# A change to a kernel

A Trainium2 kernel in raw Bass. Each change is traced through the code before it is run; then its result is given, and at the end why.

## The inputs

The reference program's inputs, by name, type and shape:

~~~text
L0_attn_hidden_states: float32 [2, 512, 512]
L0_attn_in_proj_w: float32 [18560, 512]
L0_attn_conv_w: float32 [10240, 1, 4]
L0_attn_conv_b: float32 [10240]
L0_attn_dt_bias: float32 [128]
L0_attn_D: float32 [128]
L0_attn_norm_w: float32 [8192]
L0_attn_out_proj_w: float32 [512, 8192]
L0_ffn_W_q: int32 [512, 512]
L0_ffn_scales: float32 [512, 8]
L0_ffn_zeros: float32 [512, 8]
L0_ffn_mask: int32 [512, 512]
L0_ffn_scale2: float32 [512, 1]
L0_ffn_bias: float32 [512]
L1_attn_Wq: float32 [4096, 512]
L1_attn_Wk: float32 [1024, 512]
L1_attn_Wv: float32 [1024, 512]
L1_attn_Wo: float32 [512, 4096]
L1_ffn_gate_wq: int32 [1376, 512]
L1_ffn_up_wq: int32 [1376, 512]
L1_ffn_down_wq: int32 [512, 1376]
L1_ffn_gate_scale: float32 [1376]
L1_ffn_up_scale: float32 [1376]
L1_ffn_down_scale: float32 [512]
~~~

## The kernel

This version passes the check below. Parts that the changes do not touch are left out, as marked.

~~~python
from collections import namedtuple
from contextlib import ExitStack
import concourse.bass as bass
from concourse import mybir
F32 = mybir.dt.float32
F16 = mybir.dt.float16
BF16 = mybir.dt.bfloat16
I32 = mybir.dt.int32
ALU = mybir.AluOpType
ACT = mybir.ActivationFunctionType
AX = mybir.AxisListType
P = 128
HS = 512
KT = HS // P
NB = 2
T = 512
TOK = NB * T
TT = TOK // P
CH = T // P
NG = 8
# ... lines 21 to 30 left out
def rest(words):
    return words.bitcast(F16)[..., 0::2]
# ... lines 33 to 35 left out
    def sb(self, name, shape, dt=F32, ctx=None):
        return (ctx or self.ctx).enter_context(self.nc.sbuf_tensor(name, shape, dt))
    def sem(self, name):
        return self.ctx.enter_context(self.nc.semaphore(name))
def product(nc, out, lhs, rhs, first, last, skip=False):
    nc.tensor.matmul(out, lhs[0], rhs[0], start=first, stop=False, skip_group_check=skip)
# ... lines 42 to 45 left out
def tile_at(g, m):
    if isinstance(g, int) and not 0 <= 16 * g + m <= LAST_TILE:
        return None
    gg, mm = g + m // 16, m % 16
    return Tile(g * 16 + m, gg, mm // 8, mm % 8, gg * 2 + mm // 8)
def is_last_unit(t):
    return isinstance(t.u, int) and t.u == NG * NB - 1
CONV_X = [0, 1, 2, 4, 5, 7, 8, 9]
CONV_B, CONV_C = 3, 6
def conv_of_slot(s, kind):
    if kind == "x":
        return s.u * 10 + (5 + (s.i if is_last_unit(s) else CONV_X[s.i]))
    return s.u * 10 + (5 + (CONV_B if kind == "B" else CONV_C))
# ... lines 59 to 71 left out
def wait(eng, sem, value):
    if not (isinstance(value, int) and value <= 0):
        eng.wait_ge(sem, value)
class Scan:
    def __init__(self, k, io, aw, ctx):
        self.k, self.nc, self.io = k, k.nc, io
        def sb(name, shape, dt=F32):
            return k.sb(name, shape, dt, ctx)
# ... lines 80 to 83 left out
        self.wo_lo = [sb(f"wolo{i}", [P, HS], F16) for i in range(XT)]
# ... lines 85 to 95 left out
        S = k.sem
# ... lines 97 to 102 left out
        self.step = S("step")
        self.wx_ok, self.wz_ok, self.wo_ok, self.wo_lead = S("wx_ok"), S("wz_ok"), S("wo_ok"), S("wo_lead")
        self.xp_ready, self.tap_done, self.conv_step, self.xc_done = S("xp_ready"), S("tap_done"), S("conv_step"), S("xc_done")
    def hold(self, sp, sem, value):
        sp.wait_ge(sem, value)
        sp.sem_inc(self.step, 1)
    def load_bc(self, sp, g, j):
        sp.dma_start(self.wx[j][:], self.io["w_xbc"][bass.ds(g, 1), j].squeeze(0)).then_inc(self.wbc_in[j], 16)
    def load_wx(self, sp, g, i):
        if not (isinstance(g, int) and g == 0):
# ... lines 113 to 117 left out
    def load_wo(self, sp, g, i):
        if not (isinstance(g, int) and g * XT + i < 2):
# ... lines 120 to 127 left out
    def load_ecs(self, sp, t):
        j = t.i % 4
        if not (isinstance(t.n, int) and t.n < 2):
# ... lines 131 to 151 left out
    def project(self, w, b, bank, sem):
        k, x = self.k, slice(b * T, (b + 1) * T)
        for kt in range(KT):
            mm = product(self.nc, k.bank[bank][:, :], (lead(w[:, kt]), rest(w[:, kt])), (k.xhi[:, kt, x], k.xlo[:, kt, x]),
                         kt == 0, kt == KT - 1)
        mm.then_inc(sem, 1)
    def tap(self, act, q, bank, dst, g, b, j):
        act.wait_ge(self.xp_ready, q + 1)
        self.nc.scalar.activation(dst[:], self.k.bank[bank][:, :], ACT.Identity, scale=self.taps[:, bass.ds(g, 1), b, j, 3:4].squeeze(1),
                                  bias=self.taps[:, bass.ds(g, 1), b, j, 4:5].squeeze(1)).then_inc(self.tap_done, 1)
# ... lines 162 to 172 left out
def setup(k, io, sc):
    nc = k.nc
    with ExitStack() as tmp:
# ... lines 176 to 197 left out
        first = [(0, 0, sc.xcB), (1, 1, sc.xcC[0]), (2, 2, sc.xc[0]), (3, 3, sc.xc[1]), (4, 6, sc.xc[2])]
        def tokens(b):
            return slice(b * T, (b + 1) * T)
        with nc.Block() as block:
# ... lines 202 to 242 left out
            def _(pe):
                pe.wait_ge(dt_in, 16 * 2)
                for b in range(NB):
                    for kt in range(KT):
                        if b == 0:
                            pe.wait_ge(hid_in[kt], 16)
                        elif kt == 0:
# ... lines 250 to 252 left out
                def project(q):
                    tile, bank, _ = first[q]
                    pe.wait_ge(sc.wx_ok, tile + 1)
                    sc.project(sc.wx[tile], 0, bank, sc.xp_ready)
# ... lines 257 to 276 left out
                project(0)
                project(1)
                turn_table(0)
                turn_table(1)
                project(2)
                turn_table(2)
                project(3)
                turn_table(3)
                project(4)
# ... lines 286 to 288 left out
            def _(act):
# ... lines 290 to 295 left out
                def exp_of(b):
                    act.wait_ge(v, 6 * b + NEG)
                    nc.scalar.activation(t1[:, tokens(b)], t1[:, tokens(b)], ACT.Exp).then_inc(a, 1)
                def log_of(b):
                    act.wait_ge(a, 5 * b + EXP)
                    nc.scalar.activation(t1[:, tokens(b)], t1[:, tokens(b)], ACT.Ln, bias=1.0).then_inc(a, 1)
                def decays(b):
                    act.wait_ge(v, 6 * b + CUM)
                    nc.scalar.activation(ecsT[:, tokens(b)], cs[:, tokens(b)], ACT.Exp).then_inc(a, 1)
                    for c in range(CH * b, CH * b + CH):
                        s = slice(c * P, (c + 1) * P)
                        last = nc.scalar.activation(wdecT[:, s], cs[:, s], ACT.Exp, scale=-1.0,
                                                    bias=cs[:, (c + 1) * P - 1:(c + 1) * P])
                    last.then_inc(a, 1)
                    nc.scalar.activation(cdT[:, CH * b:CH * b + CH], cs[:, b * T + P - 1:(b + 1) * T:P], ACT.Exp).then_inc(a, 1)
# ... lines 311 to 315 left out
                def tap(q):
                    tile, bank, dst = first[q]
# ... lines 318 to 339 left out
                for q in range(5):
                    sc.silu(act, q, first[q][2])
            @block.vector
            def _(dve):
# ... lines 344 to 371 left out
                def conv(q):
                    tile, bank, dst = first[q]
# ... lines 374 to 408 left out
class Linear:
    def __init__(self, k, io, sc, free, ctx):
# ... lines 411 to 419 left out
        self.mean16 = k.sb("mean16", [P, P], F16, ctx)
        self.sc_ones = sc.ones
        S = k.sem
# ... lines 423 to 463 left out
    def ones(self, act):
        self.nc.scalar.activation(self.mean16[:], self.sc_ones[:], ACT.Copy, scale=1.0 / P).then_inc(self.ones_ok, 1)
# ... lines 466 to 484 left out
def mixer(k, io, sc, aw):
    nc = k.nc
    with ExitStack() as tmp:
        def sb(name, shape, dt=F32):
            return k.sb(name, shape, dt, tmp)
        E = [sb(f"E{i}", [P, 2, CH, P]) for i in range(4)]
# ... lines 491 to 495 left out
        yhi = [sb(f"yhi{i}", [P, T], F16) for i in range(2)]
        ylo = [sb(f"ylo{i}", [P, T], F16) for i in range(2)]
# ... lines 498 to 504 left out
        S = k.sem
        y_ready, st_ready, xt_ready, z_ready = S("y_ready"), S("st_ready"), S("xt_ready"), S("z_ready")
        out_half, cb_ready, bt_ready, ss_ready = S("out_half"), S("cb_ready"), S("bt_ready"), S("ss_ready")
        clip_done, exp_done, sq_done, hi_done, gz_done, bt_done = S("clip_done"), S("exp_done"), S("sq_done"), S("hi_done"), S("gz_done"), S("bt_done")
# ... lines 509 to 513 left out
        def slots(eng, first, slot):
            first()
# ... lines 516 to 530 left out
        def bank_SS(units, b):
            return Y if isinstance(units, int) and units == NG * NB else k.bank[ring_bank(b, USE_SS)]
        def next_unit(s):
            return None if is_last_unit(s) else Tile(s.u * 8 + 8, s.g + s.b, 1 - s.b, 0, s.u + 1)
        with nc.Block() as block:
            @block.sync
            def _(sp):
                def first():
# ... lines 539 to 587 left out
                def slot(g, m):
                    s = tile_at(g, m)
                    more = not (isinstance(s.g, int) and s.g == NG - 1)
# ... lines 591 to 617 left out
                slots(sp, first, slot)
            @block.tensor
            def _(pe):
# ... lines 621 to 641 left out
                def turn_x(g, m):
                    t = tile_at(g, m)
                    pe.wait_ge(sc.xc_done, conv_of_tile(g, m) + 1)
                    wait(pe, s_step, 3 * t.n)
# ... lines 646 to 648 left out
                def gate(t):
                    pe.wait_ge(sc.wz_ok, t.g * XT + (t.i + 1))
                    wait(pe, y_done, t.n)
                    sc.project(sc.wz[t.i], t.b, 2, z_ready)
# ... lines 653 to 684 left out
                def first():
# ... lines 686 to 711 left out
                def slot(g, m):
# ... lines 713 to 716 left out
                    if s.i == 0 and not (isinstance(s.u, int) and s.u == 0):
# ... lines 718 to 720 left out
                    if t:
                        free_bank(s)
                        pe.wait_ge(sc.wx_ok, t.g * CT + (t.i + 3))
                        sc.project(sc.wx[2 + t.i], t.b, ring_bank(s.b, x_use(s)), sc.xp_ready)
# ... lines 725 to 731 left out
                    if nu and s.i == 2:
                        pe.wait_ge(sc.conv_step, 3 * (conv_of_slot(s, "B") - 2) + 3)
                        pe.wait_ge(sc.wx_ok, nu.g * CT + 1)
                        sc.project(sc.wx[0], nu.b, ring_bank(s.b, USE_B), sc.xp_ready)
                    if nu and s.i == 4:
                        pe.wait_ge(sc.conv_step, 3 * (conv_of_slot(s, "C") - 2) + 3)
                        pe.wait_ge(sc.wx_ok, nu.g * CT + 2)
                        sc.project(sc.wx[1], nu.b, ring_bank(s.b, USE_C), sc.xp_ready)
# ... lines 740 to 746 left out
                slots(pe, first, slot)
# ... lines 748 to 777 left out
            def _(act):
                def decays(t):
                    act.wait_ge(sc.csr_in[t.i % 2], (t.g * 8 + (t.b * 4 + t.i // 2 + 1)) * 16)
                    for h in range(2):
                        for c in range(CH):
                            ins = nc.scalar.activation(E[t.i % 4][:, h, c], sc.csr[t.i % 2][:, h, c * P:(c + 1) * P], ACT.Relu,
                                                       scale=-1.0, bias=head(sc.cst, t, c, h))
                    ins.then_inc(clip_done, 1)
                def exps(t):
                    act.wait_ge(clip_done, t.n + 1)
                    nc.scalar.activation(E[t.i % 4][:], E[t.i % 4][:], ACT.Exp, scale=-1.0).then_inc(exp_done, 1)
# ... lines 789 to 793 left out
                def leading(t):
                    nc.scalar.activation(yhi[t.i % 2][:], u[t.i % 2][:], ACT.Copy, scale=chan(sc.nw, t)).then_inc(hi_done, 1)
# ... lines 796 to 801 left out
                def first():
                    decays(tile_at(0, 0))
                    decays(tile_at(0, 1))
                    exps(tile_at(0, 0))
# ... lines 806 to 808 left out
                def slot(g, m):
                    s = tile_at(g, m)
                    if m % 2 == 0:
                        for d in (1, 2):
                            if tile_at(g, m + d):
                                exps(tile_at(g, m + d))
# ... lines 815 to 819 left out
                    if t:
                        q = conv_of_slot(s, "x")
                        wait(act, y_done, s.n)
# ... lines 823 to 856 left out
                slots(act, first, slot)
# ... lines 858 to 879 left out
            def _(dve):
                def masked(t):
                    dve.wait_ge(exp_done, t.n + 1)
# ... lines 883 to 914 left out
                def add_output(units, b, half):
                    if half == 0:
                        dve.wait_ge(rstd_done, units)
                        dve.wait_ge(sc.resid_in, 16)
                    dve.wait_ge(out_half, units * 16 - (1 - half))
                    for c in (2 * half, 2 * half + 1):
                        add_chunk(b, c)
                def first():
# ... lines 923 to 928 left out
                    masked(tile_at(0, 0))
                    turned_x(tile_at(0, 1))
                def slot(g, m):
                    s, n1, n2, n3 = (tile_at(g, m + d) for d in range(4))
                    nu = next_unit(s)
                    ended = s.i == 0 and not (isinstance(s.u, int) and s.u == 0)
# ... lines 935 to 941 left out
                    if n1:
                        state(n1, 1)
                        state(n1, 2)
                        masked(n1)
                    if ended:
                        mean_square(s.u, s.b)
                    def taps(kind, dst, t, j, behind=(None, None)):
                        q = conv_of_slot(s, kind)
                        bank = ring_bank(s.b, x_use(s) if kind == "x" else USE_B if kind == "B" else USE_C)
# ... lines 951 to 970 left out
                    if ended:
                        for half in range(2):
                            add_output(s.u, 1 - s.b, half)
# ... lines 974 to 994 left out
                slots(dve, first, slot)
# ... lines 996 to 1021 left out
            def _(pool):
# ... lines 1023 to 1032 left out
                def accumulate(t):
# ... lines 1034 to 1037 left out
                    wait(pool, acc_done, t.n)
# ... lines 1039 to 1042 left out
                def first():
# ... lines 1044 to 1046 left out
                def slot(g, m):
                    s, mm = tile_at(g, m), m % 16
                    more = not (isinstance(s.g, int) and s.g == NG - 1)
# ... lines 1050 to 1054 left out
                    if s.i == 0 and not (isinstance(s.u, int) and s.u == 0):
# ... lines 1056 to 1096 left out
                slots(pool, first, slot)
# ... lines 1098 to 1106 left out
class LayerNorm:
    def __init__(self, k, name):
# ... lines 1109 to 1113 left out
        S = k.sem
        self.stats_done, self.aggr_done, self.var_eps = S(name + "stats_done"), S(name + "aggr_done"), S(name + "var_eps")
        self.rstd_done, self.shift_done, self.normed = S(name + "rstd"), S(name + "shift"), S(name + "normed")
        self.turned, self.hi, self.lo = S(name + "turned"), S(name + "hi"), S(name + "lo")
# ... lines 1118 to 1125 left out
    def remainder(self, dve, t, bank, e):
        dve.wait_ge(self.turned, e + 1)
# ... lines 1128 to 1137 left out
        self.nc.gpsimd.tensor_tensor(rstd, rstd, self.k.mhalf[:], ALU.pow).then_inc(self.rstd_done, 1)
        pool.wait_ge(self.rstd_done, e + 1)
        self.nc.gpsimd.tensor_scalar(self.shift[:, one], self.mv[:, e % TT, 0:1], rstd, -1.0,
                                     ALU.mult, ALU.mult).then_inc(self.shift_done, 1)
    def normalise(self, act, t, e):
        act.wait_ge(self.shift_done, e + 1)
        self.nc.scalar.activation(self.k.resid[:, t], self.k.resid[:, t], ACT.Identity, scale=self.rstd[:, e % TT:e % TT + 1],
                                  bias=self.shift[:, e % TT:e % TT + 1]).then_inc(self.normed, 1)
    def leading(self, act, t, bank, e):
        act.wait_ge(self.turned, e + 1)
        self.nc.scalar.copy(self.k.xhi[:, :, t * P:(t + 1) * P],
                            bank[:, :].rearrange("p (i t) -> p i t", t=P)).then_inc(self.hi, 1)
    def turn(self, pe, t, bank, e):
        pe.wait_ge(self.normed, e + 1)
        for i in range(KT):
            mm = self.nc.tensor.transpose(bank[:, i * P:(i + 1) * P], self.k.resid[:, t, i * P:(i + 1) * P], self.k.ident[:])
        mm.then_inc(self.turned, 1)
# ... lines 1155 to 1164 stand in the diff
    def __init__(self, k, io, ctx):
        self.k, self.nc, self.io = k, k.nc, io
        def sb(name, shape, dt=F32):
            return k.sb(name, shape, dt, ctx)
        self.wq, self.wkv = [sb("wq0", [P, KT, HS])], [sb("wkv0", [P, KT, 2 * P])]
        self.cos, self.sin, self.mask = sb("cos", [P, T]), sb("sin", [P, T]), sb("causal", [P, P])
        S = k.sem
        self.tabs_in, self.w_in, self.wo_in = S("tabs_in"), [S(f"aw_in{i}") for i in range(2)], [S(f"awo_in{i}") for i in range(2)]
        self.w_ok = S("aw_ok")
    def other_buffers(self, ctx):
        def sb(name, shape):
            return self.k.sb(name, shape, F32, ctx)
        self.wq.append(sb("wq1", [P, KT, HS]))
        self.wkv.append(sb("wkv1", [P, KT, 2 * P]))
        self.wo = [sb(f"awo{i}", [P, QH, HS]) for i in range(2)]
    def load_kv(self, sp, g, s):
# ... lines 1181 to 1191 left out
    def split(self, s, i):
        w = self.wkv[s][:] if i == 0 else (self.wq if i < 3 else self.wo)[s][:, 0:2] if i % 2 else (self.wq if i < 3 else self.wo)[s][:, 2:4]
        self.nc.gpsimd.tensor_tensor(rest(w), w, lead(w), ALU.subtract).then_inc(self.w_ok, 1)
# ... lines 1195 to 1198 left out
        pool.wait_ge(self.w_in[0], 32)
        self.split(0, 1)
        self.split(0, 2)
    def split_first_wo(self, pool):
        pool.wait_ge(self.wo_in[0], 16)
        self.split(0, 3)
        self.split(0, 4)
def attention(k, io, aw):
    nc = k.nc
    with ExitStack() as tmp:
        def sb(name, shape, dt=F32):
            return k.sb(name, shape, dt, tmp)
        wq, wkv, wo = aw.wq, aw.wkv, aw.wo
        cos, sin = aw.cos, aw.sin
        tabs_in, w_in, wo_in, w_ok = aw.tabs_in, aw.w_in, aw.wo_in, aw.w_ok
        kT = sb("kT", [P, T])
# ... lines 1215 to 1243 stand in the diff
            return (g, 1) if b == 0 else (g + 1, 0)
        def later(g, b, h, d):
            if h + d < QH:
                return g, b, h + d
            return None if is_last(g, b) else (*unit_after(g, b), h + d - QH)
        def ring_uses(g, b, h):
            uses = [("q", later(g, b, h, 3))] if later(g, b, h, 3) else []
            if h == 1 and not is_last(g, b):
                uses += [("k", unit_after(g, b)), ("v", unit_after(g, b))]
            if not (isinstance(g, int) and g == 0 and b == 0):
                uses += [("o", h)]
# ... lines 1255 to 1270 stand in the diff
                body(s, s, 0)
            with eng.Fori(1, NG // 2 - 1) as p:
                for s in range(2):
                    body(p * 2 + s, s, p)
            for s in range(2):
                body(NG - 2 + s, s, NG // 2 - 1)
        with nc.Block() as block:
            @block.sync
            def _(sp):
# ... lines 1280 to 1289 stand in the diff
                turn(0, 0)
                def body(g, s, p):
                    for b in range(NB):
                        for h in range(QH):
                            n = item(g, b, h)
                            if later(g, b, h, 1):
                                turn(n + 1, h + 1)
                            if isinstance(g, int) and g < 2:
                                load_swiglu(k, io, sp, n)
                            if b == 0 and h == QH - 1 and not (isinstance(g, int) and g in (0, NG - 1)):
                                sp.wait_ge(proj_ready, ring(g, 0, QH - 1, 1)[0] + 1)
                                aw.load_wo(sp, g + 1, 1 - s)
                            if b == 1 and h == 0 and not (isinstance(g, int) and g >= NG - 2):
                                sp.wait_ge(proj_ready, ring(g, 1, 0, 0)[0] + 1)
                                aw.load(sp, g + 2, s)
                pairs(sp, body)
            @block.tensor
            def _(pe):
                def project(kind, bank, s, b, h):
                    x = slice(b * T, (b + 1) * T)
                    if kind in "qk":
                        for kt in range(KT):
                            w = wq[s][:, kt, h * P:(h + 1) * P] if kind == "q" else wkv[s][:, kt, 0:P]
                            mm = product(nc, bank[:, :], (lead(w), rest(w)), (k.xhi[:, kt, x], k.xlo[:, kt, x]),
                                         kt == 0, kt == KT - 1)
                    else:
                        for t in range(CH):
                            x = slice(b * T + t * P, b * T + (t + 1) * P)
                            for kt in range(KT):
                                w = wkv[s][:, kt, P:2 * P]
# ... lines 1320 to 1344 stand in the diff
                        x = slice(t * P, (t + 1) * P)
                        w = wo[s][:, h]
                        mm = product(nc, bank[:, :], (ohi[b][:, h, x], olo[b][:, h, x]), (lead(w), rest(w)),
                                     h == 0, h == QH - 1)
                    mm.then_inc(proj_ready, 1)
                pe.wait_ge(w_ok, 1)
                for i, (kind, h) in enumerate((("k", 0), ("v", 0), ("q", 0), ("q", 1), ("q", 2))):
# ... lines 1352 to 1391 stand in the diff
                        ln.turn(pe, 2, k.bank[4], N + 2)
                    if t == 1:
                        pe.wait_ge(ln.lo, N + 1)
                        ln.turn(pe, 3, k.bank[2], N + 3)
                    if t == 3:
                        pe.wait_ge(ln.lo, N + 2)
                        ln.turn(pe, 4, k.bank[3], N + 4)
                pe.wait_ge(ln.lo, N + 3)
                ln.turn(pe, 5, k.bank[4], N + 5)
            @block.scalar
# ... lines 1402 to 1420 stand in the diff
                    nc.scalar.copy(qhi[h % 4][:], qT[h % 2][:]).then_inc(q_hi, 1)
                def leading_k(u, b):
                    act.wait_ge(k_ok, u + 1)
                    nc.scalar.copy(khi[b][:], kT[:]).then_inc(kv_hi, 1)
                def leading_v(u, b, ahead, bank):
# ... lines 1426 to 1454 stand in the diff
                                ln.leading(act, h - 2, k.bank[h], N + h - 2)
                pairs(act, body)
                for t, bank in ((2, 4), (3, 2), (4, 3), (5, 4)):
                    if t < 5:
                        ln.normalise(act, t + 1, N + t + 1)
                    ln.leading(act, t, k.bank[bank], N + t)
            @block.vector
            def _(dve):
                def rotate(dst, rot, bank, sem, before):
                    nc.vector.tensor_tensor(dst[:], bank[:, :], cos[:], ALU.mult).then_inc(sem, 1)
                    nc.vector.tensor_tensor(rot[0:64], bank[64:P, :], sin[0:64], ALU.mult).then_inc(sem, 1)
                    nc.vector.tensor_tensor(rot[64:P], bank[0:64, :], sin[64:P], ALU.mult).then_inc(sem, 1)
                    dve.wait_ge(sem, before + 3)
                    dve.sem_inc(proj_free, 1)
                def serve(kind, ahead, bank, n, u, b, h):
                    dve.wait_ge(proj_ready, ahead + 1)
                    if kind == "k" and not (isinstance(u, int) and u == 0):
                        dve.wait_ge(k_lo, u)
                    if kind == "q":
                        rotate(qT[h % 2], qrot[h % 2], bank, q_mul, 3 * n)
                    elif kind == "k":
                        rotate(kT, krot, bank, k_mul, 3 * u)
                    else:
                        dve.wait_ge(kv_hi, 2 * u + 2)
                        nc.vector.tensor_tensor(vlo[b][:], bank[:, :].rearrange("p (t d) -> p t d", d=P), vhi[b][:],
                                                ALU.subtract).then_inc(v_lo, 1)
                        dve.wait_ge(v_lo, u + 1)
# ... lines 1482 to 1495 stand in the diff
                    dve.wait_ge(exp_done, n + 1)
# ... lines 1497 to 1509 stand in the diff
                    nc.vector.tensor_tensor(tile, bank[:, :], tile, ALU.add).then_inc(added, 1)
                    dve.wait_ge(added, u * CH + (t + 1))
# ... lines 1512 to 1527 stand in the diff
                            n = item(g, b, h)
# ... lines 1529 to 1562 stand in the diff
            @block.gpsimd
            def _(pool):
                def add_k(u, b):
                    pool.wait_ge(k_mul, 3 * u + 3)
                    nc.gpsimd.tensor_tensor(kT[:], kT[:], krot[:], ALU.add).then_inc(k_ok, 1)
                def add_q(n, h):
                    pool.wait_ge(q_mul, 3 * n + 3)
                    nc.gpsimd.tensor_tensor(qT[h % 2][:], qT[h % 2][:], qrot[h % 2][:], ALU.add).then_inc(q_ok, 1)
                def rest_of_q(n, h):
                    pool.wait_ge(q_hi, n + 1)
                    nc.gpsimd.tensor_tensor(qlo[h % 4][:], qT[h % 2][:], qhi[h % 4][:], ALU.subtract).then_inc(q_lo, 1)
                def rest_of_k(u, b):
                    pool.wait_ge(kv_hi, 2 * u + 1)
                    nc.gpsimd.tensor_tensor(klo[b][:], kT[:], khi[b][:], ALU.subtract).then_inc(k_lo, 1)
                add_k(0, 0)
                add_q(0, 0)
                rest_of_k(0, 0)
# ... lines 1580 to 1584 left out
                def body(g, s, p):
                    for b in range(NB):
                        for h in range(QH):
                            n = item(g, b, h)
                            if is_last(g, b) and h >= 1:
                                ln.scale_and_shift(pool, h - 1, N + h - 1)
                            if later(g, b, h, 2):
# ... lines 1592 to 1594 left out
                            if later(g, b, h, 3):
# ... lines 1596 to 1598 left out
                            i = (None, None, 0, 1, 2, None, 3, 4)[QH * b + h]
# ... lines 1600 to 1605 left out
                            if isinstance(g, int) and g >= NG - 2:
                                convert_swiglu(k, pool, item(g, b, h) - item(NG - 2, 0, 0))
# ... lines 1608 to 1615 left out
def load_swiglu(k, io, sp, n):
# ... lines 1617 to 1619 left out
    elif n < 2 * KT + 5:
        t = (n - 2 * KT) * 2
        sp.dma_start(k.di[:, t:t + 2], io["down_w"][t * P:(t + 2) * P].rearrange("(t p) n -> p t n", p=P)).then_inc(k.ffn_in, 16)
    elif n == 2 * KT + 5:
        sp.dma_start(k.di[0:LAST, IT - 1], io["down_w"][(IT - 1) * P:INTER]).then_inc(k.ffn_in, 16)
    elif n == 2 * KT + 6:
# ... lines 1626 to 1628 left out
FFN_STEPS = 4 * QH
def convert_swiglu(k, pool, step):
    if step == 0:
        pool.wait_ge(k.ffn_in, 16 * FFN_LOADS)
    j = step // 2
    if step % 2 == 0:
# ... lines 1635 to 1640 left out
def swiglu(k, io, out):
    nc = k.nc
    with ExitStack() as tmp:
        def sb(name, shape, dt=F32):
            return k.sb(name, shape, dt, tmp)
# ... lines 1646 to 1648 left out
        hhi = [sb(f"hhi{i}", [P, T], F16) for i in range(2)]
        hlo = [sb(f"hlo{i}", [P, T], F16) for i in range(2)]
        add = [sb(f"down{i}", [P, HS]) for i in range(CH)]
        ln = k.norms[0]
        S = k.sem
# ... lines 1654 to 1668 left out
        with nc.Block() as block:
# ... lines 1670 to 1677 left out
            def _(pe):
                def gate_up(n, b, i, parity, rows):
                    x = slice(b * T, (b + 1) * T)
                    q = par(b, parity)
                    if isinstance(n, int) and n == 0:
                        pe.wait_ge(gu_ok, KT)
                    if not (isinstance(n, int) and n < 2):
# ... lines 1685 to 1690 left out
                    if isinstance(n, int) and n == 0:
                        pe.wait_ge(gu_ok, 2 * KT)
                    if not (isinstance(n, int) and n < 2):
# ... lines 1694 to 1699 left out
                def down(n, b, i, parity, rows, first, last):
                    q = par(b, parity)
                    if b == 0 and first:
# ... lines 1703 to 1706 left out
                    for t in range(CH):
                        if first and b:
# ... lines 1709 to 1711 left out
                        nc.tensor.matmul(k.bank[4 + t][:, :], hhi[q][0:rows, x], w, start=first, stop=False,
# ... lines 1713 to 1717 left out
                def body(n, b, i, parity, rows, first, last):
                    if b and first:
                        pe.wait_ge(ln.lo, LAST_NORM)
                    gate_up(n, b, i, parity, rows)
                    if first and b == 0:
                        for t in (6, 7):
                            ln.turn(pe, t, k.bank[t], THIRD_NORM + t)
                    if first:
                        if b:
                            down(n - 1, b - 1, IT - 1, (IT - 1) % 2, LAST, False, True)
                    else:
                        down(n - 1, b, i - 1, 1 - parity, P, isinstance(i, int) and i == 1, False)
# ... lines 1730 to 1732 left out
            def _(act):
                act.wait_ge(k.ffn_in, 16 * FFN_LOADS)
                def body(n, b, i, parity, rows, first, last):
                    q = par(b, parity)
                    if first and b == 0:
# ... lines 1738 to 1740 left out
                    if not (isinstance(n, int) and n < 2):
                        act.wait_ge(h_done, n - 1)
                    nc.scalar.activation(th[q][0:rows], k.bank[q][0:rows, :], ACT.Silu,
                                         scale=k.gs[0:rows, bass.ds(i, 1)]).then_inc(silu_done, 1)
                    act.wait_ge(h_done, n + 1)
                    nc.scalar.copy(hhi[q][0:rows], h[q][0:rows]).then_inc(hi_done, 1)
                    if first and b == 0:
# ... lines 1748 to 1756 left out
            def _(dve):
# ... lines 1758 to 1763 left out
                def body(n, b, i, parity, rows, first, last):
# ... lines 1765 to 1769 left out
                    if first and b == 0:
# ... lines 1771 to 1775 left out
                    def scale(t):
# ... lines 1777 to 1785 left out
                    if last and b == 0:
                        for t in range(CH):
                            scale(t)
                    if last and b:
                        for t in range(CH):
                            scale(t)
# ... lines 1792 to 1794 left out
                    elif last:
                        for t in range(CH):
                            add_down(t)
                    if b and isinstance(i, int) and i == 1:
# ... lines 1799 to 1803 left out
            def _(pool):
                for t in (6, 7):
                    ln.scale_and_shift(pool, t, THIRD_NORM + t)
                def body(n, b, i, parity, rows, first, last):
# ... lines 1808 to 1816 left out
def program(nc, io, out):
    with ExitStack() as ctx:
        k = Core(nc, ctx)
        k.bank = [ctx.enter_context(nc.psum_tensor(f"bank{i}", [P, 512], F32)) for i in range(8)]
        k.resid = k.sb("resid", [P, TT, HS])
        k.xhi = k.sb("xhi", [P, KT, TOK], F16)
        k.xlo = k.sb("xlo", [P, KT, TOK], F16)
# ... lines 1824 to 1902 left out
def kernel(**inputs):
# ... lines 1904 to 1908 left out
    for name, a in layouts({n: np.asarray(a) for n, a in inputs.items()}).items():
        a = np.ascontiguousarray(a)
        arrays["in_" + name] = a
        io[name] = nc.dram_tensor("in_" + name, a.shape, mybir.dt.from_np(a.dtype), kind="ExternalInput").ap()
    for name in ("cs_rows", "ecs_rows"):
        io[name] = nc.dram_tensor(name, (NG, HPG, TOK), F32, kind="Internal").ap()
    out = nc.dram_tensor("out", (NB, T, HS), F32, kind="ExternalOutput").ap()
    program(nc, io, out.rearrange("b (c p) n -> p (b c) n", p=P))
    return run_bass_kernel_spmd(nc, [arrays], core_ids=[0]).results[0]["out"]
~~~

## The check

Each version is built for the chip and then run in the instruction-level simulator with its race detector on. The run must end, and the outputs must be finite and agree with the reference within bounds. A version can fail by a data race, a semaphore race, a deadlock, NaN or inf, wrong values, a read of memory that it has not written, or a refusal by the build. The simulator fills memory that was never written with NaN and refuses most reads of bytes that still belong to an earlier tile. The race detector takes semaphore waits and drains, with what follows from them, as order. Queue order serves between TensorE's matmuls and transposes, except in the row-tile case below; on another engine it does not order a compute instruction's write after an earlier compute instruction's read, whatever the distance. It also counts as data races, when nothing orders them, two engines on one PSUM bank and 32-partition quadrant, reads included; two matmuls from different row tiles of one tiling mode into one bank and quadrant; and two Pool instructions in which different Q7 cores both read or both write the same 16 partitions, the cores being counted from each operand's start partition. A wait on an engine's compute instruction covers its earlier compute instructions. Most reads of SBUF or PSUM bytes last written under another tensor's name are refused, padding included.

## Change 1, to the kernel above

~~~diff
--- before.py
+++ after.py
@@ -1155,10 +1155,9 @@
 THIRD_NORM, LAST_NORM = TT, 2 * TT
 QH = 4
 SCALE = float(P) ** -0.5
-P_OFF = [896, 1024, 512, 0]
-S_AT = [(3, 384), (4, 0), (3, 0), (2, 0)]
 P_BLOCKS = 20
-RING = (0, 1, 5, 6)
+S_AT = [[(3, 384), (4, 0), (3, 0), (2, 0)], [(6, 384), (4, 256), (6, 0), (5, 0)]]
+HALVED = (1, 3, 2, 0)
 W_PIECES = 5
 P_SCALE = 1024.0
 class AttentionWeights:
@@ -1215,29 +1214,30 @@
         qT = [sb(f"qT{i}", [P, T]) for i in range(2)]
         qrot = [sb(f"qrot{i}", [P, T]) for i in range(2)]
         krot = sb("krot", [P, T])
-        pr = sb("probs", [P, 1280])
         qhi, qlo = ([sb(f"q{n}{i}", [P, T], F16) for i in range(4)] for n in ("hi", "lo"))
         khi, klo = ([sb(f"k{n}{i}", [P, T], F16) for i in range(NB)] for n in ("hi", "lo"))
         vhi, vlo = ([sb(f"v{n}{i}", [P, CH, P], F16) for i in range(NB)] for n in ("hi", "lo"))
         ph = [sb(f"phalves{i}", [P, P_BLOCKS * P], F16) for i in range(2)]
-        pt = sb("pturned", [P, P_BLOCKS, P], F16)
+        pt = [sb(f"pturned{i}", [P, P_BLOCKS, P], F16) for i in range(2)]
         ohi, olo = ([sb(f"o{n}{i}", [P, QH, T], F16) for i in range(NB)] for n in ("hi", "lo"))
         mx = [sb(f"mx{i}", [P, CH]) for i in range(2)]
         nmx = [sb(f"nmx{i}", [P, CH]) for i in range(2)]
         sums = [sb(f"sums{i}", [P, CH]) for i in range(2)]
         rsum = [sb(f"rsum{i}", [P, CH]) for i in range(2)]
         S = k.sem
-        proj_ready, sc_ready, pt_in, pv_ready = S("aproj_ready"), S("sc_ready"), S("pt_in"), S("pv_ready")
+        proj_ready, sc_ready, pt_in, pv_ready = S("aproj_ready"), S("sc_ready"), [S(f"pt_in{i}") for i in range(2)], S("pv_ready")
         proj_free, q_mul, k_mul = S("aproj_free"), S("q_mul"), S("k_mul")
         q_ok, k_ok = S("q_ok"), S("k_ok")
         max_done, nmax_done, exp_done, scaled, rsum_done = S("max_done"), S("nmax_done"), S("aexp_done"), S("sums_scaled"), S("rsum_done")
         masked = S("amasked")
         q_hi, q_lo, kv_hi, k_lo, v_lo = S("q_hi"), S("q_lo"), S("kv_hi"), S("k_lo"), S("v_lo")
-        p_hi, p_lo, step = S("p_hi"), S("p_lo"), S("att_step")
+        p_hi, p_lo, p_lo1, step = S("p_hi"), S("p_lo"), S("p_lo1"), S("att_step")
         ohi_done, pv_free, added = S("ohi_done"), S("pv_free"), S("att_added")
         ln, N = k.norms[0], THIRD_NORM
         def item(g, b, h):
             return (g * NB + b) * QH + h
+        def turned(g, b, h):
+            return (g * NB + b) * (QH // 2) + h // 2
         def is_last(g, b):
             return isinstance(g, int) and g == NG - 1 and b == NB - 1
         def unit_after(g, b):
@@ -1255,16 +1255,19 @@
             return uses
         def leading_blocks(h, i):
             return ph[h % 2][:].rearrange("p (b t) -> p b t", t=P)[:, i + 1:6 * i + 2:5, :]
-        def probs(i):
-            return pr[:, P_OFF[i]:P_OFF[i] + (i + 1) * P].rearrange("p (b t) -> p b t", t=P)
+        def scores_at(h, i):
+            bank, at = S_AT[h % 2][i]
+            return k.bank[bank][:, at:at + (i + 1) * P]
+        def probs(h, i):
+            return scores_at(h, i).rearrange("p (b t) -> p b t", t=P)
         PRO = 5
         def ring(g, b, h, i):
             ahead = sum(len(ring_uses(g, b, x)) for x in range(h)) + i
             if not (isinstance(g, int) and g == 0 and b == 0):
                 ahead -= QH
-            return (g * NB + b) * 10 + (PRO + ahead), k.bank[RING[(b * 10 + PRO + ahead) % 4]]
+            return (g * NB + b) * 10 + (PRO + ahead), k.bank[(PRO + ahead) % 2]
         def ring_free(pe, ahead):
-            wait(pe, proj_free, ahead - 3)
+            wait(pe, proj_free, ahead - 1)
         LAST_OUT = (NG * NB - 1) * 10 + (PRO - QH) + 5
         def pairs(eng, body):
             for s in range(2):
@@ -1280,10 +1283,10 @@
                 def turn(n, h):
                     sp.wait_ge(p_lo, n + 1)
                     sp.sem_inc(step, 1)
-                    if not (isinstance(n, int) and n == 0):
-                        sp.wait_ge(pv_ready, n)
+                    if not (isinstance(n, int) and n < 2):
+                        sp.wait_ge(pv_ready, n - 1)
                         sp.sem_inc(step, 1)
-                    sp.dma_start_transpose(out=pt[:], in_=ph[h % 2][:]).then_inc(pt_in, 16)
+                    sp.dma_start_transpose(out=pt[h % 2][:], in_=ph[h % 2][:]).then_inc(pt_in[h % 2], 16)
                 aw.load_wo(sp, 0, 0)
                 aw.load(sp, 1, 1)
                 aw.load_wo(sp, 1, 1)
@@ -1320,25 +1323,25 @@
                                 mm = product(nc, bank[:, t * P:(t + 1) * P], (k.xhi[:, kt, x], k.xlo[:, kt, x]),
                                              (lead(w), rest(w)), kt == 0, kt == KT - 1)
                     mm.then_inc(proj_ready, 1)
-                def scores(n, g, b, h, first=False):
+                def scores(n, g, b, h):
                     pe.wait_ge(q_lo, n + 1)
                     pe.wait_ge(k_lo, (g * NB + b) + 1)
-                    if not first:
-                        pe.wait_ge(exp_done, n)
+                    wait(pe, p_lo, n - 1)
                     for i in (3, 2, 0, 1):
-                        bank, at = S_AT[i]
-                        out = k.bank[bank][:, at:at + (i + 1) * P]
+                        if i == 1:
+                            wait(pe, p_lo1, n)
+                        out = scores_at(h, i)
                         q, ks = slice(i * P, (i + 1) * P), slice(0, (i + 1) * P)
                         mm = product(nc, out, (qhi[h % 4][:, q], qlo[h % 4][:, q]), (khi[b][:, ks], klo[b][:, ks]), True, True)
                     mm.then_inc(sc_ready, 1)
-                def attend(n, g, b):
+                def attend(n, g, b, h):
                     pe.wait_ge(pv_free, n + 1)
                     pe.wait_ge(v_lo, (g * NB + b) + 1)
-                    pe.wait_ge(pt_in, 16 * n + 16)
+                    pe.wait_ge(pt_in[h % 2], 16 * turned(g, b, h) + 16)
                     for j in range(CH):
                         out = k.bank[7][:, j * P:T].rearrange("p (i t) -> p i t", t=P)
                         mm = product(nc, out, (vhi[b][:, j], vlo[b][:, j]),
-                                     (pt[:, 6 * j + 1:5 * j + 5], pt[:, 6 * j:16 + j:5]), j == 0, j == CH - 1)
+                                     (pt[h % 2][:, 6 * j + 1:5 * j + 5], pt[h % 2][:, 6 * j:16 + j:5]), j == 0, j == CH - 1)
                     mm.then_inc(pv_ready, 1)
                 def output(b, bank, s, t):
                     for h in range(QH):
@@ -1352,40 +1355,39 @@
                     if i >= 2:
                         pe.wait_ge(w_ok, 3)
                     ring_free(pe, i)
-                    project(kind, k.bank[RING[i % 4]], 0, 0, h)
-                scores(0, 0, 0, 0, first=True)
+                    project(kind, k.bank[i % 2], 0, 0, h)
+                scores(0, 0, 0, 0)
                 scores(1, 0, 0, 1)
                 def body(g, s, p):
                     for b in range(NB):
                         for h in range(QH):
                             n = item(g, b, h)
-                            uses = ring_uses(g, b, h)
-                            for i, (kind, what) in enumerate(uses):
+                            for i, (kind, what) in enumerate(ring_uses(g, b, h)):
                                 ahead, bank = ring(g, b, h, i)
+                                ring_free(pe, ahead)
                                 if kind == "o":
-                                    continue
-                                ring_free(pe, ahead)
-                                gg, bb = what[0], what[1]
-                                pe.wait_ge(w_ok, W_PIECES * gg + (3 if kind == "q" else 1))
-                                project(kind, bank, s if b == 0 or bb == 1 else 1 - s, bb, what[2] if kind == "q" else 0)
-                            m = later(g, b, h, 2)
-                            if m:
-                                scores(item(*m), *m)
-                            attend(n, g, b)
-                            for i, (kind, what) in enumerate(uses):
-                                if kind == "o":
-                                    ahead, bank = ring(g, b, h, i)
-                                    ring_free(pe, ahead)
                                     if what == 0:
+                                        pe.wait_ge(pv_free, n + 1)
                                         pe.wait_ge(w_ok, W_PIECES * (g + b))
                                     output(1 - b, bank, s if b else 1 - s, what)
+                                else:
+                                    gg, bb = what[0], what[1]
+                                    pe.wait_ge(w_ok, W_PIECES * gg + (3 if kind == "q" else 1))
+                                    project(kind, bank, s if b == 0 or bb == 1 else 1 - s, bb, what[2] if kind == "q" else 0)
+                                if kind == "q":
+                                    m = later(g, b, h, 2)
+                                    scores(item(*m), *m)
+                            m = later(g, b, h, 2)
+                            if m and not later(g, b, h, 3):
+                                scores(item(*m), *m)
+                            attend(n, g, b, h)
                             if is_last(g, b) and h >= 2:
-                                pe.wait_ge(exp_done, NG * NB * QH)
+                                pe.wait_ge(p_lo, NG * NB * QH - 1)
                                 ln.turn(pe, h - 2, k.bank[h], N + h - 2)
                 pairs(pe, body)
                 pe.wait_ge(pv_free, NG * NB * QH + 1)
                 for t in range(CH):
-                    ahead, bank = LAST_OUT + t, k.bank[RING[(LAST_OUT + t) % 4]]
+                    ahead, bank = LAST_OUT + t, k.bank[(LAST_OUT + t) % 2]
                     ring_free(pe, ahead)
                     output(1, bank, (NG - 1) % 2, t)
                     if t == 0:
@@ -1402,19 +1404,16 @@
             def _(act):
                 def exps(n, h):
                     act.wait_ge(nmax_done, n + 1)
-                    wait(act, p_lo, n)
                     for i in (3, 2, 0, 1):
-                        bank, at = S_AT[i]
-                        ins = nc.scalar.activation(pr[:, P_OFF[i]:P_OFF[i] + (i + 1) * P], k.bank[bank][:, at:at + (i + 1) * P],
-                                                   ACT.Exp, bias=nmx[h % 2][:, i:i + 1], scale=SCALE,
+                        ins = nc.scalar.activation(scores_at(h, i), scores_at(h, i), ACT.Exp, bias=nmx[h % 2][:, i:i + 1], scale=SCALE,
                                                    accum_out=sums[h % 2][:, i:i + 1])
                     ins.then_inc(exp_done, 1)
-                def leading_p(n, h):
+                def leading_p(n, h, of_parity):
                     act.wait_ge(exp_done, n + 1)
                     act.wait_ge(rsum_done, n + 1)
-                    wait(act, pt_in, 16 * n - 16)
-                    for i in range(CH):
-                        nc.scalar.activation(leading_blocks(h, i), probs(i), ACT.Copy,
+                    wait(act, pt_in[h % 2], 16 * of_parity)
+                    for i in HALVED:
+                        nc.scalar.activation(leading_blocks(h, i), probs(h, i), ACT.Copy,
                                              scale=rsum[h % 2][:, i:i + 1]).then_inc(p_hi, 1)
                 def leading_q(n, h):
                     act.wait_ge(q_ok, n + 1)
@@ -1426,29 +1425,29 @@
                     act.wait_ge(proj_ready, ahead + 1)
                     nc.scalar.copy(vhi[b][:], bank[:, :].rearrange("p (t d) -> p t d", d=P)).then_inc(kv_hi, 1)
                 leading_k(0, 0)
-                leading_v(0, 0, 1, k.bank[RING[1]])
+                leading_v(0, 0, 1, k.bank[1])
                 leading_q(0, 0)
                 leading_q(1, 1)
                 exps(0, 0)
                 leading_q(2, 2)
-                leading_p(0, 0)
+                leading_p(0, 0, 0)
                 exps(1, 1)
                 def body(g, s, p):
                     for b in range(NB):
                         for h in range(QH):
                             n = item(g, b, h)
                             if later(g, b, h, 1):
-                                leading_p(n + 1, h + 1)
+                                leading_p(n + 1, h + 1, turned(g, b, h + 1))
                             if later(g, b, h, 3):
                                 leading_q(n + 3, h + 3)
+                            if later(g, b, h, 2):
+                                exps(n + 2, h + 2)
                             if h == 1 and not is_last(g, b):
                                 leading_k(g * NB + b + 1, 1 - b)
                                 leading_v(g * NB + b + 1, 1 - b, *ring(g, b, h, 2))
                             act.wait_ge(pv_ready, n + 1)
                             nc.scalar.activation(ohi[b][:, h], k.bank[7][:, :], ACT.Copy,
                                                  scale=1.0 / P_SCALE).then_inc(ohi_done, 1)
-                            if later(g, b, h, 2):
-                                exps(n + 2, h + 2)
                             if is_last(g, b) and h >= 1:
                                 ln.normalise(act, h - 1, N + h - 1)
                             if is_last(g, b) and h >= 2:
@@ -1482,14 +1481,13 @@
                         dve.sem_inc(proj_free, 1)
                 def maxima(n, h):
                     dve.wait_ge(sc_ready, n + 1)
-                    for i, (bank, at, blocks) in enumerate(((2, 3 * P, 1), (3, 2 * P, 2), (4, P, 1))):
-                        x = k.bank[bank][:, at:at + blocks * P].rearrange("p (b t) -> p b t", t=P)
+                    for i, blocks in ((3, 1), (2, 2), (1, 1)):
+                        bank, at = S_AT[h % 2][i]
+                        x = k.bank[bank][:, at + i * P:at + (i + blocks) * P].rearrange("p (b t) -> p b t", t=P)
                         nc.vector.tensor_tensor(x, x, aw.mask[:].unsqueeze(1).to_broadcast([P, blocks, P]), ALU.add).then_inc(masked, 1)
                     for i in (3, 2, 0, 1):
-                        bank, at = S_AT[i]
-                        dve.wait_ge(masked, 3 * n + (1, 3, 2, 2)[(3, 1, 2, 0).index(i)])
-                        nc.vector.tensor_reduce(mx[h % 2][:, i:i + 1], k.bank[bank][:, at:at + (i + 1) * P], AX.X,
-                                                ALU.max).then_inc(max_done, 1)
+                        dve.wait_ge(masked, 3 * n + (2, 3, 2, 1)[i])
+                        nc.vector.tensor_reduce(mx[h % 2][:, i:i + 1], scores_at(h, i), AX.X, ALU.max).then_inc(max_done, 1)
                     dve.wait_ge(max_done, 4 * n + 4)
                     nc.vector.tensor_scalar(nmx[h % 2][:], mx[h % 2][:], -SCALE, None, ALU.mult).then_inc(nmax_done, 1)
                 def scales(n, h):
@@ -1497,13 +1495,13 @@
                     nc.vector.tensor_scalar(sums[h % 2][:], sums[h % 2][:], 1.0 / P_SCALE, None, ALU.mult).then_inc(scaled, 1)
                     dve.wait_ge(scaled, n + 1)
                     nc.vector.reciprocal(rsum[h % 2][:], sums[h % 2][:]).then_inc(rsum_done, 1)
-                def rest_of_p(n, h):
-                    for i in range(CH):
-                        dve.wait_ge(p_hi, 4 * n + i + 1)
+                def rest_of_p(n, h, first):
+                    for i in HALVED[:1] if first else HALVED[1:]:
+                        dve.wait_ge(p_hi, 4 * n + (4, 1, 4, 2)[i])
                         out = ph[h % 2][:, 5 * i * P:(6 * i + 1) * P].rearrange("p (b t) -> p b t", t=P)
-                        ins = nc.vector.scalar_tensor_tensor(out=out, in0=probs(i), scalar=rsum[h % 2][:, i:i + 1],
+                        ins = nc.vector.scalar_tensor_tensor(out=out, in0=probs(h, i), scalar=rsum[h % 2][:, i:i + 1],
                                                              in1=leading_blocks(h, i), op0=ALU.mult, op1=ALU.subtract)
-                    ins.then_inc(p_lo, 1)
+                    ins.then_inc(p_lo1 if first else p_lo, 1)
                 def add_output(b, ahead, bank, t, u):
                     dve.wait_ge(proj_ready, ahead + 1)
                     tile = k.resid[:, CH * b + t]
@@ -1512,16 +1510,17 @@
                     dve.sem_inc(proj_free, 1)
                 dve.sem_inc(pv_free, 1)
                 dve.wait_ge(tabs_in, 48)
-                serve("k", 0, k.bank[RING[0]], 0, 0, 0, 0)
-                serve("v", 1, k.bank[RING[1]], 0, 0, 0, 0)
+                serve("k", 0, k.bank[0], 0, 0, 0, 0)
+                serve("v", 1, k.bank[1], 0, 0, 0, 0)
                 for h in range(3):
                     if h == 2:
                         dve.wait_ge(q_lo, 1)
-                    serve("q", 2 + h, k.bank[RING[(2 + h) % 4]], h, 0, 0, h)
+                    serve("q", 2 + h, k.bank[h % 2], h, 0, 0, h)
                 maxima(0, 0)
                 scales(0, 0)
-                rest_of_p(0, 0)
+                rest_of_p(0, 0, True)
                 maxima(1, 1)
+                rest_of_p(0, 0, False)
                 def body(g, s, p):
                     for b in range(NB):
                         for h in range(QH):
@@ -1529,34 +1528,33 @@
                             uses = ring_uses(g, b, h)
                             if later(g, b, h, 1):
                                 scales(n + 1, h + 1)
+                                rest_of_p(n + 1, h + 1, True)
                             for i, (kind, what) in enumerate(uses):
                                 ahead, bank = ring(g, b, h, i)
                                 if kind == "q":
                                     dve.wait_ge(q_lo, n + 2)
                                     serve(kind, ahead, bank, n + 3, 0, what[1], what[2])
+                            if later(g, b, h, 2):
+                                maxima(n + 2, h + 2)
                             if later(g, b, h, 1):
-                                rest_of_p(n + 1, h + 1)
+                                rest_of_p(n + 1, h + 1, False)
                             for i, (kind, what) in enumerate(uses):
                                 ahead, bank = ring(g, b, h, i)
                                 if kind in "kv":
                                     serve(kind, ahead, bank, 0, g * NB + b + 1, what[1], 0)
-                            if later(g, b, h, 2):
-                                maxima(n + 2, h + 2)
+                                elif kind == "o":
+                                    add_output(1 - b, ahead, bank, what, g * NB + b - 1)
                             dve.wait_ge(ohi_done, n + 1)
                             nc.vector.scalar_tensor_tensor(out=olo[b][:, h], in0=k.bank[7][:, :], scalar=1.0 / P_SCALE,
                                                            in1=ohi[b][:, h], op0=ALU.mult,
                                                            op1=ALU.subtract).then_inc(pv_free, 1)
-                            for i, (kind, what) in enumerate(uses):
-                                if kind == "o":
-                                    ahead, bank = ring(g, b, h, i)
-                                    add_output(1 - b, ahead, bank, what, g * NB + b - 1)
                             if is_last(g, b):
                                 ln.moments(dve, h, N + h)
                                 if h >= 2:
                                     ln.remainder(dve, h - 2, k.bank[h], N + h - 2)
                 pairs(dve, body)
                 for t in range(CH):
-                    add_output(1, LAST_OUT + t, k.bank[RING[(LAST_OUT + t) % 4]], t, NG * NB - 1)
+                    add_output(1, LAST_OUT + t, k.bank[(LAST_OUT + t) % 2], t, NG * NB - 1)
                     if t < 2:
                         ln.moments(dve, CH + t, N + CH + t)
                     ln.remainder(dve, 2 + t, k.bank[(4, 2, 3, 4)[t]], N + 2 + t)
~~~

### Trace

**Step 1. The hunks.**
- Constants: `S_AT` gains a table per head parity. Even uses banks 3, 4, 2; odd uses 6, 4, 5. `HALVED` is new, `RING` and `P_OFF` go.
- Buffers: `pr` goes, `pt` becomes two. `pt_in` becomes two semaphores, `p_lo1` is new, `turned` counts items per parity.
- `probs` now names PSUM; `ring` uses banks 0 and 1; `ring_free` waits `ahead - 1`.
- SP: `turn` waits `pv_ready` at `n - 1`.
- PE: `scores` waits `p_lo` and `p_lo1`; it follows the q projection, and outputs precede `attend`.
- ACT: `exps` works in place, `leading_p` follows `HALVED`, `exps(n + 2)` moves earlier.
- DVE: `maxima` uses both tables, `rest_of_p` is split, `add_output` moves before the `olo` write.

**Step 2. Space and operands.** `pr` freed 1280*4 = 5120 bytes per partition; the second `pt` takes 20*128*2 = 5120. The sum is unchanged. Two more semaphores are allocated; the whole count sits partly in omitted lines. `exps` writes fp32 to PSUM from ACT, which the Trainium skill allows. `scalar_tensor_tensor` has one PSUM tensor, `probs(h, i)`; `leading_blocks` and `rsum` are SBUF. Legal.

**Step 3. Score layout.** Even: i=2 at bank 3 columns 0..383, i=0 at 384..511, i=1 at bank 4 0..255, i=3 fills bank 2. Odd: the same in 6 and 5, with i=1 at bank 4 256..511. Masks: i=3 covers its last block; i=2 with two blocks covers columns 256..511, so i=2's and i=0's diagonal blocks; i=1 covers at+128..at+255. The reduce waits `(2, 3, 2, 1)[i]`: i=3 needs 1, i=2 and i=0 need 2, i=1 needs 3. They match the issue order.

**Step 4. Does bank 4, shared by both parities, collide?** For n=1, PE meets `wait(pe, p_lo1, n)`, value 1, before i=1. `p_lo1` reaches 1 when `rest_of_p(0, 0, True)` ends. That DVE read waited `p_hi` 1, the first of `HALVED`, i=1; so ACT's read of bank 4 has ended, and `exp_done` preceded it. Item 0 touches bank 4 no more. For n=2 the value is 2, and so on. The PSUM page warns that start clears bits across the bank, but the other half is dead by then. Ordered.

**Step 5. Do ACT and DVE read one bank together while halving?** ACT order is 1, 3, 2, 0 with one `p_hi` each. DVE waits `(4, 1, 4, 2)[i]`: i=1 after 1, i=3 after 2, i=2 and i=0 after 4. Banks 4 and 2/5 hold no other block of the item, and bank 3/6 waits for both of its ACT reads. Meanwhile the other item's three banks are different. `exps` follows `nmax_done`, which covers masks and reduces.

**Step 6. Reuse of the parity banks and scalars.** `scores(n)` waits `p_lo` n-1, so item n-2 has been fully halved. n=2 needs 1, from `rest_of_p(0, 0, False)`. `mx` and `nmx` of n+2 are written after `sc_ready`, hence after that `p_lo`. `rsum` of n+2 follows `exp_done` n+3, which leads back through `sc_ready` to `p_lo` n+1, so DVE's own read is covered too. `sums` is rewritten by ACT after `leading_p` waited `rsum_done`.

**Step 7. The transposes.** `leading_p(n + 1, h + 1, turned(g, b, h + 1))`: n=0 gives 0; n=1 gives 1, so 16 on `pt_in[0]`; at h=3 `turned` yields 2u+2, right for item 4u+4. `attend` waits 16*(turned+1): item 2 gives 32, item 127 gives 64*16. `turn(n)` waits `pv_ready` n-1, so `attend(n-2)` has consumed that `pt` half, having waited its DMA. Only one DMA per semaphore is then in flight. Two transposes may overlap, but both come from SP, and the Trainium skill's DMA page calls corruption a matter of different streams.

**Step 8. Ring of two banks.** Use a waits for a-1 frees, so use a-2 is free. Unit 0 has uses 5..10, unit 1 starts 10+5-4 = 11, unit 15 starts at 151, with five uses to 155; `LAST_OUT` is 156, bank 0. Ten per unit is even, so parity holds across units. PE order q, k, v, o equals index order, and DVE frees in that order. The v bank is freed after `kv_hi`, so ACT's read is covered.

**Step 9. Could the waits form a cycle?** Prologue: q0 needs k free, q1 needs v free; `leading_k` and `leading_v` need only pool's `add_k`. PE stops in `scores(1)` at i=1 for `p_lo1` 1. DVE runs `maxima(0)`, `scales(0)`, `rest_of_p(0, True)`, then `maxima(1)`; ACT runs `exps(0)`, `leading_q(2)`, `leading_p(0)` before `exps(1)`. It proceeds.

Body at h=1: PE projects q, then `scores(n+2)` needs `q_lo` n+3, `p_lo` n+1 (DVE's previous trip) and `p_lo1` n+2 (DVE at the start of this trip). `p_lo1` needs `leading_p(n+1)`, ACT's first item, fed by `exps(n+1)` of the last trip. DVE serves q, then `maxima(n+2)`, the rest of p, then k and v. PE's v needs q free, its output needs k free. ACT reaches `leading_k` after `exps(n+2)`, which needs only those scores, and before `pv_ready`. The q and k steps on pool sit partly in omitted lines; the printed waits close no cycle with them.

At h=0 the first output waits `pv_free` n+1, the `olo` write of item n-1, in DVE's previous trip.

**Step 10. Buffers behind the moved work.** `qhi[(h+3) % 4]` is rewritten after `q_ok`, which follows the projection and so `scores(n-1)`. `khi[1-b]` and `vhi[1-b]` are rewritten after this unit's k and v projections, beyond all attends of the unit before. `ohi` is rewritten after `pv_ready`, later than output h=3 of the earlier unit. Bank 7 is guarded by `pv_free` n+1.

**Step 11. Last unit.** At h=0 `later(..., 3)` exists, so scores of 126 follow q; at h=1 the extra branch issues 127; h=2 and 3 issue none. `ln.turn` into banks 2 and 3 waits `p_lo` 127, so item 126, their last user, is done. Bank 4 is turned after `attend(127)`, whose transpose waited `p_lo` 128. `add_output(0, ..., h)` still precedes `ln.moments(dve, h)`, and ends on its `added` wait.

**Step 12. Weighing.** No race, cycle or miscount was found. The riskiest new access is item n+1's write of bank 4 beside item n's probabilities; `wait(pe, p_lo1, n)` closes it, with `p_hi` behind it. Remaining doubt lies in the omitted pool lines and the semaphore total. The forecast is a pass.

Verdict before the run: it passes the check (chance of passing: 86 in 100).

### Result

The version passed the check. It also gave the right result on a Trainium2 chip.

## Why change 1 passed

A near version failed with a semaphore race:

~~~text
SemaphoreRace: SP (I-9293) increments semaphore 212:pt_in from 16 to 32 and is not ordered after PE (I-9836)'s wait for it >= 16, which can be met by SP (I-9290) (incremented it to 16) and also by this update: on hardware the wait may pass after either.
~~~

From that version to this one (the hunks that bear on the fault; one other is left out):

~~~diff
--- before.py
+++ after.py
@@ -1226,5 +1226,5 @@
         rsum = [sb(f"rsum{i}", [P, CH]) for i in range(2)]
         S = k.sem
-        proj_ready, sc_ready, pt_in, pv_ready = S("aproj_ready"), S("sc_ready"), S("pt_in"), S("pv_ready")
+        proj_ready, sc_ready, pt_in, pv_ready = S("aproj_ready"), S("sc_ready"), [S(f"pt_in{i}") for i in range(2)], S("pv_ready")
         proj_free, q_mul, k_mul = S("aproj_free"), S("q_mul"), S("k_mul")
         q_ok, k_ok = S("q_ok"), S("k_ok")
@@ -1237,4 +1237,6 @@
         def item(g, b, h):
             return (g * NB + b) * QH + h
+        def turned(g, b, h):
+            return (g * NB + b) * (QH // 2) + h // 2
         def is_last(g, b):
             return isinstance(g, int) and g == NG - 1 and b == NB - 1
@@ -1336,5 +1338,5 @@
                     pe.wait_ge(pv_free, n + 1)
                     pe.wait_ge(v_lo, (g * NB + b) + 1)
-                    pe.wait_ge(pt_in, 16 * n + 16)
+                    pe.wait_ge(pt_in[h % 2], 16 * turned(g, b, h) + 16)
                     for j in range(CH):
                         out = k.bank[7][:, j * P:T].rearrange("p (i t) -> p i t", t=P)
@@ -1407,8 +1409,8 @@
                                                    accum_out=sums[h % 2][:, i:i + 1])
                     ins.then_inc(exp_done, 1)
-                def leading_p(n, h):
+                def leading_p(n, h, of_parity):
                     act.wait_ge(exp_done, n + 1)
                     act.wait_ge(rsum_done, n + 1)
-                    wait(act, pt_in, 16 * n - 16)
+                    wait(act, pt_in[h % 2], 16 * of_parity)
                     for i in HALVED:
                         nc.scalar.activation(leading_blocks(h, i), probs(h, i), ACT.Copy,
@@ -1429,5 +1431,5 @@
                 exps(0, 0)
                 leading_q(2, 2)
-                leading_p(0, 0)
+                leading_p(0, 0, 0)
                 exps(1, 1)
                 def body(g, s, p):
@@ -1436,5 +1438,5 @@
                             n = item(g, b, h)
                             if later(g, b, h, 1):
-                                leading_p(n + 1, h + 1)
+                                leading_p(n + 1, h + 1, turned(g, b, h + 1))
                             if later(g, b, h, 3):
                                 leading_q(n + 3, h + 3)
~~~

The easiest place to break is the transpose's completion count. `turn` now waits `sp.wait_ge(pv_ready, n - 1)` and skips that wait for `n < 2`, so SP can issue item 1's transpose while item 0's is still in flight.

The near version had this with a single `pt_in`. Its message shows SP's I-9293 raising the count from 16 to 32, unordered after PE I-9836's wait for 16, which I-9290 was meant to meet. The wait is `attend` of item 0, the only PE wait on `pt_in` for 16, with I-9290 and I-9293 the transposes of items 0 and 1. The rule, from the message: a wait must not be one that different, unordered increments can meet. The Trainium skill's DMA page gives the physical reason: when two DMAs in flight share one semaphore, early engine completions of the later one fill the earlier one's count. The old wait on `pv_ready` at `n` kept the transposes apart.

`.then_inc(pt_in[h % 2], 16)` gives neighbours separate semaphores. On one semaphore the next increment is item n's, and `pv_ready` n-1 means `attend` of item n-2 has passed its own wait on it. ACT's wait is ordered too: item n's transpose needs `p_lo` n+1, which follows `leading_p` of item n, the waiter for item n-2's transpose. `turned` supplies matching counts, such as 32 for item 2.

The trace in hindsight. Step 7 decided it, with "Only one DMA per semaphore is then in flight".

False steps:
- Step 7: "item 127 gives 64*16". There are 8*2*4 = 64 items; the last is 63, its `turned` is 31, so the wait is 32*16 = 512.
- Step 11 repeats the slip: "scores of 126", "issues 127", "waits `p_lo` 127", "`attend(127)`" and "`p_lo` 128" should be 62, 63, 63, 63 and 64, and its "item 126" should be 62.
- Step 5: "the other item's three banks are different". `S_AT` gives both parities bank 4; step 4 covers it.
- Step 9: `exps` "needs only those scores"; it waits `nmax_done`, set by DVE. Likewise `leading_v` does not "need only pool's `add_k`": it waits `proj_ready`, which PE has already raised.

Step 9 rested partly on omitted pool lines, and step 2 on an unseen semaphore total; the pass settles both for this version.

To carry over. When a double buffer lets a second DMA start ordered after neither the first one's completion nor the wait for it, check that the two do not count on one semaphore, and recompute every wait value per semaphore.
